# A change to a kernel

A Trainium2 kernel in raw Bass. Each change is traced through the code before it is run; then its result is given, and at the end why.

## The inputs

From the reference program:

~~~python
kernel_name = 'mk_xattn_ffn_d1_seqx_r8_17efa5'
~~~

The reference program's inputs, by name, type and shape:

~~~text
x: float32 [32, 64, 512]
ctx_4096: float32 [32, 64, 512]
L0_xattn_Wq: float32 [64, 64]
L0_xattn_bq: float32 [64]
L0_xattn_Wk: float32 [64, 64]
L0_xattn_bk: float32 [64]
L0_xattn_Wv: float32 [64, 64]
L0_xattn_bv: float32 [64]
L0_xattn_Wo: float32 [64, 64]
L0_xattn_bo: float32 [64]
L0_ffn_qweight: int32 [64, 512]
L0_ffn_qzeros: int32 [4, 64]
L0_ffn_scales: float16 [4, 512]
L0_ffn_g_idx: int32 [512]
L0_ffn_bias: float16 [512]
~~~

## The kernel

This version passes the check below. Parts that the changes do not touch are left out, as marked.

~~~python
from contextlib import ExitStack
import concourse.bass as bass
from concourse import mybir
F32 = mybir.dt.float32
BF16 = mybir.dt.bfloat16
F16 = mybir.dt.float16
I32 = mybir.dt.int32
ALU = mybir.AluOpType
ACT = mybir.ActivationFunctionType
AX = mybir.AxisListType
P = 128
B, C, T = 32, 64, 512
H, WIN = 8, 16
HD = C // H
HH = H // 2
PAIRS = 2
NB = 2 * PAIRS
STEPS = B // NB
QB = 16
KB = 32
NU = T // QB
LEFT = WIN // 2
TP = (NU - 1) * QB + KB
OCT = 8
NQ = NU // 4
NO = NU // OCT
CELLS = OCT * NB
SLOTS = 8
GROUPS, IN_F, OUT_F = 4, 512, 512
NIB = 8
KC = IN_F // P
EPS = 1e-5
MASKED = -1e30
SUM_LAG, NORM_LAG = 2, 3
TURN_LAG, REST_LAG, VALUE_LAG, TAKE_LAG = 4, 5, 6, 7
S_BANKS = 2
ENDING = 5
WARM = 2
LAST_ON_BANK = {0: 6, 1: 7}
class Step:
    def __init__(self, i, k):
        self.i, self.k = i, k
        self.par = k % 2
    def after(self, per, event=0):
        return self.i * (2 * per) + (self.k * per + event + 1)
    def before(self, per):
        return self.i * (2 * per) + self.k * per
    def shift(self, d):
        return Step(self.i, self.k + d)
def run_steps(eng, step, ending):
    step(Step(0, 0), False, False, True, True)
    step(Step(0, 1), False, True, True, True)
    for k in range(2, STEPS - 1):
        step(Step(0, k), True, True, True, True)
    step(Step(0, STEPS - 1), True, True, True, False, range(ENDING))
    ending(Step(0, STEPS - 1), Step(0, STEPS - 2))
def lagged(s, lag, cur, done, at):
    if s >= lag:
        return [(at, s - lag)] if cur else []
    return [(at.shift(-1), s - lag + SLOTS)] if done else []
def lagged_octet(s, lag, cur, done, at):
    return [(st, k // 2) for st, k in lagged(s, lag, cur, done, at) if k % 2 == 0]
def build(nc, x, ctx_in, wq, bq, wk, bk, wv, bv, wo, bo, qweight, qzeros, scales, g_idx, bias, out):
# ... lines 64 to 66 left out
    with ExitStack() as es:
        def sb(name, shape, dt=F32):
            return es.enter_context(nc.sbuf_tensor(name, shape, dt))
        def ps(name):
            return es.enter_context(nc.psum_tensor(name, [P, 512], F32))
        def sem(name):
            return es.enter_context(nc.semaphore(name))
# ... lines 74 to 77 left out
        rstd, shift, rstd2, shift2 = (sb(name, [P, PAIRS]) for name in ("rstd", "shift", "rstd2", "shift2"))
# ... lines 79 to 86 left out
        v_parts = [sb(f"v_parts{i}", [P, 2, 2 * NU * KB], F16) for i in range(2)]
        v_diag = sb("v_diag", [P, 2, NU, H, NB, HD], F16)
        row_max = sb("row_max", [P, S_BANKS, 16], BF16)
        probs = sb("probs", [P, NU // OCT, OCT, NB, KB])
        row_sum = sb("row_sum", [P, 2, CELLS])
        half_sum = sb("half_sum", [P, CELLS, KB // 2])
        inv_sum = sb("inv_sum", [P, 2, CELLS])
        pt = sb("pt", [P, 2, 2, 4, P], F16)
        att = [sb(f"att{i}", [P, NQ, 2, 64]) for i in range(2)]
        xr_sb = sb("xr_sb", [P, PAIRS, T])
        x1s = [sb(f"x1{i}", [P, PAIRS, T]) for i in range(2)]
        stats2 = sb("stats2", [P, PAIRS, 6])
        mean_var2 = sb("mean_var2", [P, PAIRS, 2])
        minus_half = sb("minus_half", [P, PAIRS])
        gate = sb("gate", [P, 1])
        shift_i = sb("shift_i", [P, 1], I32)
        x2 = sb("x2", [P, PAIRS, T])
        x2t = sb("x2t", [P, PAIRS, 2 * KC * P], F16)
        ff16 = sb("ff16", [P, PAIRS, T], F16)
        wq_t = sb("wq_t", [P, P])
        wk_t = sb("wk_t", [P, P])
        wv_t = sb("wv_t", [P, P])
        wo_t = sb("wo_t", [P, 4, P])
        biases = sb("biases", [P, 5])
        bq_sb, bk_sb, bo_sb, bv_sb = biases[:, 0:1], biases[:, 1:2], biases[:, 2:3], biases[:, 3:5]
# ... lines 112 to 123 left out
        def carve(n, dt):
            taken[0] += 2 * n
            return scratch[:, taken[0] - 2 * n:taken[0]].bitcast(dt)
        part_i, part_f = carve(4, I32), carve(4, F32)
        col_i, col_f = carve(P, I32), carve(P, F32)
        ahead, before, beyond = carve(KB, F32), carve(KB, F32), carve(KB, F32)
# ... lines 130 to 133 left out
        s_pair = es.enter_context(nc.psum_tensor("ps_s", [P, 2, 512], F32))
        t_pair = es.enter_context(nc.psum_tensor("ps_t", [P, 2, 512], F32))
        ps_s = [s_pair[:, i, :] for i in range(S_BANKS)]
        ps_t = [t_pair[:, i, :] for i in range(2)]
        ps_o = es.enter_context(nc.psum_tensor("ps_o", [P, 2, 512], F32))
# ... lines 139 to 160 left out
        xr_in = sem("xr_in")
# ... lines 162 to 166 left out
        x1_stats = sem("x1_stats")
# ... lines 168 to 197 left out
        valued = sem("valued")
        att_ready = sem("att_ready")
        wo_done = sem("wo_done")
        x1_ready = sem("x1_ready")
        x2_ready = sem("x2_ready")
        ft_main = sem("ft_main")
        ft_done = sem("ft_done")
        ft_out = sem("ft_out")
        ff_done = sem("ff_done")
        ff_out = sem("ff_out")
        ff_biased = sem("ff_biased")
        out_ready = sem("out_ready")
        last_var = sem("last_var")
        last_rstd = sem("last_rstd")
        N_FFN_LOADS = 3
        N_BIAS_LOADS = 4
        N_LATE_LOADS = 2
        SPREAD = 16 * H
        K_SPREAD = 16 * 2 * PAIRS
        def x_row(at, view):
            if isinstance(at.i, int):
                return view[2 * at.i + at.k]
            return view[bass.ds(at.i * 2 + at.k, 1), :, :, :].rearrange("n p q t -> (n p) q t")
        def bank_of_probs(k):
            return probs[:, k // 2, 4 * (k % 2):4 * (k % 2) + 4, :, :].rearrange("p u b w -> p (u b w)")
        def q_bank(at, pr):
            return ps_o[:, 0, :] if at.k == 0 and pr == 1 else ps_m[0][:, :]
        def k_bank(at, pr):
            return ps_o[:, 1, :] if at.k == 0 and pr == 1 else ps_m[1][:, :]
        def bias_halves(eng, tile, vector):
            for b in range(2):
                eng.dma_start(tile[b * C:(b + 1) * C, :], vector.rearrange("(h c) -> c h", c=HD).unsqueeze(2),
                              allow_slow_non_contiguous=True).then_inc(biases_in, 16)
        def spread_k(eng, at, pr):
            eng.wait_ge(k_rest, at.after(2, pr))
            if at.k < 2:
                eng.wait_ge(k_zeroed, at.k + 1)
            else:
                eng.wait_ge(scored, at.shift(-1).before(8))
            for b in range(2):
                rows = slice(b * C, (b + 1) * C)
                eng.dma_start(k_diag[at.par][rows, pr, b, :, LEFT:LEFT + T], k_parts[rows, :, pr, :]
                              ).then_inc(k_spread, 16)
        def zeros_of_q(half):
            return q_diag[:, half, :, :, :].rearrange("p u h t -> p (u h t)").bitcast(F32)
        def zeros_of_k(par):
            return k_diag[par][:, :, :, :, :].rearrange("p q b a t -> p (q b a t)").bitcast(F32)
        def is_last(at):
            return at.k == STEPS - 1
        def turn_bank(at, q):
            return (ps_s if is_last(at) and q >= 6 else ps_t)[q % 2]
        def value_banks(at, o):
            return t_pair if is_last(at) and o == NO - 1 else ps_o
        def pt_of(at, q):
            if is_last(at) and q >= 6:
                return xn[:, q % 2, :].bitcast(F16).rearrange("p (a u c) -> p a u c", a=2, c=P)
            return pt[:, q % 2, :, :, :]
        def out_bank(at, pr):
            return (ps_s if is_last(at) else ps_m)[pr]
        def x1_of(at, pr):
            return (x_sb if is_last(at) else x1s[at.par])[:, pr, :]
        def x2_of(at, pr):
            return v_parts[1 - at.par][:, pr, 0:2 * T].bitcast(F32) if is_last(at) else x2[:, pr, :]
        def x2t_of(at, pr):
            return c_sb[:, pr, :].bitcast(F16) if is_last(at) else x2t[:, pr, :]
        def ff_of(at, pr):
            return k32[:, pr * T // 2:(pr + 1) * T // 2].bitcast(F16) if is_last(at) else ff16[:, pr, :]
        def of_head(at, o, h):
            rows = slice(h * NB * HD, (h + 1) * NB * HD)
            return (att[at.par][rows, 2 * o:2 * o + 2, :, :].rearrange("p q f (u t) -> p (q f u) t", t=QB),
                    value_banks(at, o)[rows, :, :].rearrange("p q (a h t) -> p (q a) h t", h=HH, t=QB)[:, :, h, :])
        block = es.enter_context(nc.Block())
        @block.sync
        def _(sp):
            def load_x(at):
                if at.k > 0:
                    sp.wait_ge(xn_ready, at.before(2))
                sp.dma_start(x_sb[:, :, :], x_row(at, x_v)).then_inc(x_in, 16)
            def load_c(at):
                if at.k > 0:
                    sp.wait_ge(k_done, at.before(2))
                    sp.wait_ge(v_done, at.before(2))
                sp.dma_start(c_sb[:, :, :], x_row(at, ctx_v)).then_inc(c_in, 16)
            def load_residual(at):
                if at.k > 0:
                    sp.wait_ge(x1_ready, at.before(2))
                sp.dma_start(xr_sb[:, :, :], x_row(at, x_v)).then_inc(xr_in, 16)
            def store(at, pr):
                sp.wait_ge(out_ready, at.after(2, pr))
                sp.dma_start(x_row(at, out_v)[:, pr, :], x1_of(at, pr)).then_inc(stored[pr], 16)
            def spread_q(at, half):
                sp.wait_ge(q_rest, at.after(2, 1))
                if at.k == 0:
                    sp.wait_ge(q_zeroed[half], 1)
                else:
                    sp.wait_ge(scored, at.shift(-1).after(8, 4 * half + 3))
                for h in range(H):
                    sp.dma_start(q_diag[h:P:H, half, :, h, :],
                                 q_parts[h:P:H, half, :, :, :].rearrange("p q a (u t) -> p (q a u) t", t=QB)
                                 ).then_inc(q_spread[half], 16)
            def step(at, done2, done, cur, nxt):
                more = at.k + 2 < STEPS
                for s in range(SLOTS):
# ... lines 301 to 315 left out
            def twice(w):
                return w.unsqueeze(0).broadcast_to([2, C, w.shape[1]])
# ... lines 318 to 337 left out
            load_c(Step(0, 1))
            sp.dma_start(bo_sb, twice(bo.unsqueeze(1))).then_inc(late_in, 16)
            sp.dma_start(bias_sb[:, :], bias.unsqueeze(0).broadcast_to([P, OUT_F])).then_inc(late_in, 16)
            for k in range(STEPS):
# ... lines 342 to 345 left out
            for pr in range(PAIRS):
                sp.wait_ge(stored[pr], 16 * STEPS)
        @block.gpsimd
        def _(pool):
# ... lines 350 to 356 left out
            def root(at, mv, var_done, rs, sh, rs_done):
                pool.wait_ge(var_done, at.after(4, 3))
                pool.tensor_tensor(rs[:, :], mv[:, :, 1], minus_half[:, :], ALU.pow).then_inc(rs_done, 1)
                pool.wait_ge(rs_done, at.after(2, 0))
                pool.tensor_tensor(sh[:, :], mv[:, :, 0], rs[:, :], ALU.mult).then_inc(rs_done, 1)
            def rest_of_q(at, pr):
                pool.wait_ge(q_out, at.after(2, pr))
                pool.tensor_tensor(q_parts[:, :, pr, 1, :], q32[:, :].rearrange("p (f t) -> p f t", f=2),
                                   q_parts[:, :, pr, 0, :], ALU.subtract).then_inc(q_rest, 1)
            def rest_of_k(at, pr):
                pool.wait_ge(k_out, at.after(2, pr))
                pool.tensor_tensor(k_parts[:, 1, pr, :], k32[:, :], k_parts[:, 0, pr, :],
                                   ALU.subtract).then_inc(k_rest, 1)
            def outputs(at, pr):
                if at.k == 0 and pr == 0:
                    pool.wait_ge(late_in, 16 * N_LATE_LOADS)
                pool.wait_ge(ff_out, at.after(2, pr))
                pool.tensor_tensor(ff_of(at, pr), ff_of(at, pr), bias_sb[:, :], ALU.add).then_inc(ff_biased, 1)
                pool.wait_ge(ff_biased, at.after(2, pr))
                pool.tensor_tensor(x1_of(at, pr), x1_of(at, pr), ff_of(at, pr), ALU.add).then_inc(out_ready, 1)
            def half_sums(at, o):
                pool.wait_ge(exped, at.after(8, 2 * o + 1))
                if at.k > 0 or o > 0:
                    pool.wait_ge(summed, at.before(NO) + o)
                src = probs[:, o, :, :, :].rearrange("p u b w -> p (u b) w")
                pool.tensor_tensor(half_sum[:, :, :], src[:, :, 0:KB // 2], src[:, :, KB // 2:KB],
                                   ALU.add).then_inc(halved, 1)
            def normalise(at, o):
                pool.wait_ge(inverted, at.after(NO, o))
                src = probs[:, o, :, :, :].rearrange("p u b w -> p (u b) w")
                pool.tensor_tensor(src, src, inv_sum[:, o % 2, :].unsqueeze(2).broadcast_to([P, CELLS, KB]),
                                   ALU.mult).then_inc(normed, 1)
            def step(at, done2, done, cur, nxt, slots=range(SLOTS)):
                for s in slots:
                    if cur and not done and s == 2:
                        root(at.shift(1), mean_var, x_var, rstd, shift, x_rstd)
                    if cur and s == 6 and at.k + 2 < STEPS:
                        root(at.shift(2), mean_var, x_var, rstd, shift, x_rstd)
                    for st, o in lagged_octet(s, SUM_LAG, cur, done, at):
                        half_sums(st, o)
                    for st, o in lagged_octet(s, NORM_LAG, cur, done, at):
                        normalise(st, o)
                    if done2 and s == (6 if nxt else 4):
                        outputs(at.shift(-2), 0)
                        outputs(at.shift(-2), 1)
                    if done and s == 7:
                        root(at.shift(-1), mean_var2, x1_var, rstd2, shift2, x1_rstd)
                    if nxt and s in (3, 4):
                        rest_of_q(at.shift(1), s - 3)
                    if nxt and s in (4, 5):
                        rest_of_k(at.shift(1), s - 4)
            def root_of_last(pr):
                pool.wait_ge(last_var, 3 * (pr + 1))
                one = slice(pr, pr + 1)
                pool.tensor_tensor(rstd2[:, one], mean_var2[:, pr, 1:2], minus_half[:, one], ALU.pow).then_inc(last_rstd, 1)
                pool.wait_ge(last_rstd, 2 * pr + 1)
                pool.tensor_tensor(shift2[:, one], mean_var2[:, pr, 0:1], rstd2[:, one], ALU.mult).then_inc(last_rstd, 1)
            def ending(last, prev):
                normalise(last, 1)
                half_sums(last, 2)
                normalise(last, 2)
                half_sums(last, 3)
                normalise(last, 3)
                root(prev, mean_var2, x1_var, rstd2, shift2, x1_rstd)
                pool.wait_ge(x2_ready, prev.after(2, 1))
                root_of_last(0)
                root_of_last(1)
# ... lines 424 to 429 left out
        def _(act):
            def normed_rows(pr, src, dst, rs, sh, ready):
                act.activation(dst, src, ACT.Identity, scale=rs[:, pr:pr + 1],
                               bias=sh[:, pr:pr + 1]).then_inc(ready, 1)
            def norm_x(at):
                act.wait_ge(x_rstd, at.after(2, 1))
                act.wait_ge(q_done, at.before(2))
                for pr in range(PAIRS):
                    normed_rows(pr, x_sb[:, pr, :], xn[:, pr, :], rstd, shift, xn_ready)
            def norm_x1(at, pr):
                if is_last(at):
                    act.wait_ge(last_rstd, 2 * (pr + 1))
                    act.wait_ge(v_diag_ready, at.shift(-1).after(2, 1))
                else:
                    act.wait_ge(x1_rstd, at.after(2, 1))
                    if at.k > 0:
                        act.wait_ge(ft_done, at.shift(-1).after(2, pr))
                normed_rows(pr, x1_of(at, pr), x2_of(at, pr), rstd2, shift2, x2_ready)
            def lay_out(tile, n, rows, b):
                return act.activation(tile[rows, b * C:(b + 1) * C], w_rows[rows, n, :], ACT.Copy)
# ... lines 450 to 459 left out
            def weight_turned(n, tile):
                act.wait_ge(w_turned, n + 1)
                src, dst = (ps_s + ps_t)[n][:, 0:P], tile[:, :]
                if n < 2:
                    src = src.rearrange("p (b h c) -> p b h c", b=2, c=HD)
                    dst = dst.rearrange("p (b c h) -> p b h c", b=2, c=HD)
                act.activation(dst, src, ACT.Copy).then_inc(wt_copied, 1)
# ... lines 467 to 474 left out
            def q_taken_out(at, pr):
                act.wait_ge(q_done, at.after(2, pr))
                if at.k == 0:
                    act.activation(q_parts[:, :, pr, 0, :], q_bank(at, pr).rearrange("p (f t) -> p f t", f=2),
                                   ACT.Identity, bias=bq_sb[:, 0:1]).then_inc(q_out, 1)
                    return
                act.wait_ge(q_rest, at.before(2) + pr)
                if at.k > 0 and pr == 0:
                    for half in range(2):
                        act.wait_ge(q_spread[half], at.before(SPREAD))
                act.activation(q32[:, :], ps_m[0][:, :], ACT.Identity, bias=bq_sb[:, 0:1])
                act.activation(q_parts[:, :, pr, 0, :], ps_m[0][:, :].rearrange("p (f t) -> p f t", f=2), ACT.Identity,
                               bias=bq_sb[:, 0:1]).then_inc(q_out, 1)
            def k_taken_out(at, pr):
                act.wait_ge(k_done, at.after(2, pr))
                if at.k == 0:
                    act.activation(k_parts[:, 0, pr, :], k_bank(at, pr), ACT.Identity,
                                   bias=bk_sb[:, 0:1]).then_inc(k_out, 1)
                    return
                act.wait_ge(k_rest, at.before(2) + pr)
                act.activation(k32[:, :], ps_m[1][:, :], ACT.Identity, bias=bk_sb[:, 0:1])
                if at.k > 0 and pr == 0:
                    act.wait_ge(k_spread, at.before(K_SPREAD))
                act.activation(k_parts[:, 0, pr, :], ps_m[1][:, :], ACT.Identity,
                               bias=bk_sb[:, 0:1]).then_inc(k_out, 1)
            def v_half_out(at, half):
                act.wait_ge(v_done, at.after(2, half))
                act.wait_ge(vt_ready, at.before(2))
                act.activation(v_pairs[:, 0, LEFT:LEFT + T, half], ps_m[half][:, :], ACT.Identity,
                               bias=bv_sb[:, half:half + 1]).then_inc(v_out, 1)
            def exp_bank(at, k):
                act.wait_ge(shifted, at.after(8, k))
                if at.k > 0:
                    act.wait_ge(turned, at.shift(-1).after(8, 2 * (k // 2) + 1))
                act.activation(bank_of_probs(k),
                               ps_s[k % S_BANKS][:, :], ACT.Exp, scale=float(HD) ** -0.5).then_inc(exped, 1)
            def window_bank(at, k):
                act.wait_ge(exped, at.after(8, k))
                act.activation(ps_s[k % S_BANKS][:, :].rearrange("p (c w) -> p c w", w=KB),
                               window[:, :].unsqueeze(1).broadcast_to([P, 16, KB]),
                               ACT.Copy).then_inc(windowed, 1)
            def main_of_probs(at, q):
                act.wait_ge(turned, at.after(8, q))
                if (at.k > 0 or q >= 2) and not (is_last(at) and q >= 6):
                    act.wait_ge(valued, at.before(8) + q - 1)
                act.activation(pt_of(at, q)[:, 0, :, :],
                               turn_bank(at, q)[:, :].rearrange("p (u c) -> p u c", c=P), ACT.Copy).then_inc(p_main, 1)
            def take_out(at, o):
                act.wait_ge(valued, at.after(8, 2 * o + 1))
                if o == 0 and at.k > 1:
                    act.wait_ge(wo_done, at.shift(-1).before(2))
                for h in range(HH):
                    op = act.activation(*of_head(at, o, h), ACT.Copy)
                op.then_inc(att_ready, 1)
            def main_of_x2t(at, pr):
                act.wait_ge(ft_done, at.after(2, pr))
                if at.k > 0 and not is_last(at):
                    act.wait_ge(ff_done, at.shift(-1).after(2, pr))
                act.activation(x2t_of(at, pr)[:, 0:T], out_bank(at, pr)[:, :], ACT.Copy).then_inc(ft_main, 1)
            def ffn_out(at, pr):
                act.wait_ge(ff_done, at.after(2, pr))
                if is_last(at):
                    act.wait_ge(k_rest, at.after(2, 1))
                elif at.k > 0:
                    act.wait_ge(out_ready, at.shift(-1).after(2, pr))
                act.activation(ff_of(at, pr), out_bank(at, pr)[:, :], ACT.Copy).then_inc(ff_out, 1)
            def step(at, done2, done, cur, nxt, slots=range(SLOTS)):
                for s in slots:
                    if done2 and s == 1:
# ... lines 544 to 556 left out
                        exp_bank(at, s)
                    for st, o in lagged_octet(s, TAKE_LAG, cur, done, at):
                        take_out(st, o)
                    for st, q in lagged(s, TURN_LAG, cur, done, at):
                        main_of_probs(st, q)
                    if cur:
                        window_bank(at, s)
                    if done and s == 7:
                        norm_x1(at.shift(-1), 0)
                        norm_x1(at.shift(-1), 1)
            def ending(last, prev):
                exp_bank(last, 5)
                take_out(prev, 3)
                main_of_probs(last, 1)
                window_bank(last, 5)
                exp_bank(last, 6)
                main_of_probs(last, 2)
                exp_bank(last, 7)
                main_of_probs(last, 3)
                take_out(last, 0)
                main_of_probs(last, 4)
                take_out(last, 1)
                main_of_probs(last, 5)
                main_of_probs(last, 6)
                main_of_probs(last, 7)
                norm_x1(prev, 0)
                norm_x1(prev, 1)
                take_out(last, 2)
                main_of_x2t(prev, 0)
                main_of_x2t(prev, 1)
                take_out(last, 3)
                norm_x1(last, 0)
                ffn_out(prev, 0)
                main_of_x2t(last, 0)
                norm_x1(last, 1)
                ffn_out(prev, 1)
                main_of_x2t(last, 1)
                ffn_out(last, 0)
                ffn_out(last, 1)
            act.wait_ge(biases_in, 16 * N_BIAS_LOADS)
            for pr in range(PAIRS):
                q_taken_out(Step(0, 0), pr)
            weight_turned(2, wv_t)
# ... lines 600 to 620 left out
        def _(dve):
            counts = {}
            def in_order(signal, *instructions):
                for instruction in instructions:
                    counts[signal.name] = counts.get(signal.name, 0) + 1
                    instruction.then_inc(signal, 1)
                dve.wait_ge(signal, counts[signal.name])
            def statistics(pr, src, st, stats_done):
                dve.bn_stats(st[:, pr, :], src[:, pr, :]).then_inc(stats_done, 1)
            def aggregate(at, st, stats_done, mv, var_done):
                dve.wait_ge(stats_done, at.after(2, 1))
                if at.k == 0:
                    dve.wait_ge(warmed, 1)
                dve.memset(gate[:, :], 0.0)
                for pr in range(PAIRS):
                    dve.bn_aggr(mv[:, pr, :], st[:, pr, :]).then_inc(var_done, 1)
                dve.wait_ge(var_done, at.after(4, 1))
                dve.tensor_scalar(mv[:, :, 0], mv[:, :, 0], -1.0, None, ALU.mult).then_inc(var_done, 1)
                dve.tensor_scalar(mv[:, :, 1], mv[:, :, 1], EPS, None, ALU.add).then_inc(var_done, 1)
            def moments_x(at):
                dve.wait_ge(x_in, at.before(16) + 16)
                for pr in range(PAIRS):
                    statistics(pr, x_sb, stats, x_stats)
                aggregate(at, stats, x_stats, mean_var, x_var)
            def rest_of_first_q(pr):
                dve.wait_ge(q_out, pr + 1)
                dve.scalar_tensor_tensor(q_parts[:, :, pr, 1, :],
                                         q_bank(Step(0, 0), pr).rearrange("p (f t) -> p f t", f=2), bq_sb[:, 0:1],
                                         q_parts[:, :, pr, 0, :], ALU.add, ALU.subtract).then_inc(q_rest, 1)
            def rest_of_first_k(pr):
                dve.wait_ge(k_out, pr + 1)
                dve.scalar_tensor_tensor(k_parts[:, 1, pr, :], k_bank(Step(0, 0), pr), bk_sb[:, 0:1],
                                         k_parts[:, 0, pr, :], ALU.add, ALU.subtract).then_inc(k_rest, 1)
            def rest_of_v(at, half):
                dve.wait_ge(v_out, at.after(2, half))
                dve.scalar_tensor_tensor(v_pairs[:, 1, LEFT:LEFT + T, half], ps_m[half][:, :],
                                         bv_sb[:, half:half + 1], v_pairs[:, 0, LEFT:LEFT + T, half],
                                         ALU.add, ALU.subtract).then_inc(v_rest, 1)
            def turn_v(at, part):
                dve.wait_ge(v_rest if part else v_out, at.after(2, 1))
                keys = v_pairs[:, part, :, :].rearrange("p t e -> p (t e)").bitcast(I32)
                src = bass.AP(keys.tensor, keys.offset, [keys.ap[0], [QB, NU], [1, KB]])
                dst = v_parts[at.par][:, part, :].bitcast(I32).rearrange("p (u c) -> p u c", c=KB)
                dve.transpose(dst, src).then_inc(vt_ready, 1)
            def v_diagonals(at, part, batches):
                if batches[0] == 0:
                    dve.wait_ge(vt_ready, at.after(2, 1))
                    dve.wait_ge(valued, at.before(8) - (4 if part == 0 and at.k else 0))
                blocks = slice(part * NU // 2, (part + 1) * NU // 2)
                src = v_parts[at.par][:, :, :].rearrange("p a (u h c) -> p a u h c", h=H, c=HD)[:, :, blocks]
                for b in batches:
                    op = dve.tensor_scalar(v_diag[:, :, blocks, :, b, :], src, batch_of_row[:, b:b + 1], None, ALU.mult)
                if batches[-1] == NB - 1:
                    op.then_inc(v_diag_ready, 1)
            def maxima(at, k):
                dve.wait_ge(scored, at.after(8, k))
                dve.tensor_reduce(row_max[:, k % S_BANKS, :],
                                  ps_s[k % S_BANKS][:, :].rearrange("p (c w) -> p c w", w=KB),
                                  AX.X, ALU.max).then_inc(maxed, 1)
            def invert(at, o):
                dve.wait_ge(halved, at.after(NO, o))
                dve.tensor_reduce(row_sum[:, o % 2, :], half_sum[:, :, :], AX.X, ALU.add).then_inc(summed, 1)
                dve.wait_ge(summed, at.after(NO, o))
                if at.k > 0 or o >= 2:
                    dve.wait_ge(normed, at.before(NO) + o - 1)
                dve.reciprocal(inv_sum[:, o % 2, :], row_sum[:, o % 2, :]).then_inc(inverted, 1)
            def rest_of_probs(at, q):
                dve.wait_ge(p_main, at.after(8, q))
                dve.tensor_tensor(pt_of(at, q)[:, 1, :, :], turn_bank(at, q)[:, :].rearrange("p (u c) -> p u c", c=P),
                                  pt_of(at, q)[:, 0, :, :], ALU.subtract).then_inc(p_rest, 1)
            def residual(at, pr):
                if at.k == 0 and pr == 0:
                    dve.wait_ge(late_in, 16 * N_LATE_LOADS)
                if pr == 0:
                    dve.wait_ge(xr_in, at.before(16) + 16)
                dve.wait_ge(wo_done, at.after(2, pr))
                if not is_last(at):
                    if at.k > 1:
                        dve.wait_ge(stored[pr], at.shift(-1).before(16))
                dve.scalar_tensor_tensor(x1_of(at, pr), out_bank(at, pr)[:, :], bo_sb[:, 0:1], xr_sb[:, pr, :],
                                         ALU.add, ALU.add).then_inc(x1_ready, 1)
            def moments_x1(at, pr):
                dve.wait_ge(x1_ready, at.after(2, pr))
                statistics(pr, x1s[at.par], stats2, x1_stats)
                if pr == PAIRS - 1:
                    aggregate(at, stats2, x1_stats, mean_var2, x1_var)
            def rest_of_x2t(at, pr):
                dve.wait_ge(ft_main, at.after(2, pr))
                dve.tensor_tensor(x2t_of(at, pr)[:, T:2 * T], out_bank(at, pr)[:, :], x2t_of(at, pr)[:, 0:T],
                                  ALU.subtract).then_inc(ft_out, 1)
            def outputs(at, pr):
                if at.k == STEPS - 2 and pr == 0:
                    dve.wait_ge(out_ready, at.before(2))
                dve.wait_ge(ff_out, at.after(2, pr))
                dve.tensor_tensor(ff_of(at, pr), ff_of(at, pr), bias_sb[:, :], ALU.add).then_inc(ff_biased, 1)
                dve.wait_ge(ff_biased, at.after(2, pr))
                dve.tensor_tensor(x1_of(at, pr), x1_of(at, pr), ff_of(at, pr), ALU.add).then_inc(out_ready, 1)
            def group_tables():
                dve.wait_ge(ffn_in, 16 * N_FFN_LOADS)
                zi = z_i[0:GROUPS, :].rearrange("g (w j) -> g w j", j=NIB)
                g, neg = g_f[0:GROUPS, :], gneg_f[0:GROUPS, :]
                in_order(tables, *(dve.tensor_scalar(zi[:, :, j], z_in[0:GROUPS, :], 4 * j, 15,
                                                     ALU.logical_shift_right, ALU.bitwise_and)
                                   for j in range(NIB)),
# ... lines 725 to 731 left out
            def dequantise(c):
                if c == 0:
                    dve.wait_ge(words_in, 16 * KC)
                in_order(dequant, dve.tensor_tensor(words[c], words[c],
                                                    shift_i[:, 0:1].broadcast_to([P, OUT_F]),
                                                    ALU.logical_shift_right))
                in_order(dequant, dve.tensor_scalar(words[c], words[c], 15, None, ALU.bitwise_and))
                dve.wait_ge(spread, 2 * c + 1)
                in_order(dequant, dve.tensor_tensor(lev_h, words[c], ps_t[c % 2][:, :], ALU.subtract))
                dve.wait_ge(spread, 2 * c + 2)
                in_order(dequant, dve.tensor_tensor(w_ffn[:, c, :], lev_h, ps_o[:, c % 2, :], ALU.mult))
            def step(at, done2, done, cur, nxt, slots=range(SLOTS)):
                for s in slots:
                    if cur:
# ... lines 746 to 762 left out
                        turn_v(at, 1)
                    if cur and s in (2, 4):
                        v_diagonals(at, 0, range(s - 2, s))
                    if done and s in (6, 7):
                        residual(at.shift(-1), s - 6)
                        moments_x1(at.shift(-1), s - 6)
                    if nxt and s == 7:
                        turn_v(at.shift(1), 0)
                    for st, o in lagged_octet(s, SUM_LAG, cur, done, at):
                        invert(st, o)
                    for st, q in lagged(s, REST_LAG, cur, done, at):
                        rest_of_probs(st, q)
            def moments_of_last(last, prev, pr):
                dve.wait_ge(x1_ready, last.after(2, pr))
                dve.bn_stats(stats2[:, pr, :], x1_of(last, pr)).then_inc(x1_stats, 1)
                dve.wait_ge(x1_stats, last.after(2, pr))
                dve.wait_ge(x1_rstd, prev.after(2, 1))
                dve.memset(gate[:, :], 0.0)
                dve.bn_aggr(mean_var2[:, pr, :], stats2[:, pr, :]).then_inc(last_var, 1)
                dve.wait_ge(last_var, 3 * pr + 1)
                dve.tensor_scalar(mean_var2[:, pr, 0:1], mean_var2[:, pr, 0:1], -1.0, None, ALU.mult).then_inc(last_var, 1)
                dve.tensor_scalar(mean_var2[:, pr, 1:2], mean_var2[:, pr, 1:2], EPS, None, ALU.add).then_inc(last_var, 1)
            def ending(last, prev):
                maxima(last, 5)
                rest_of_probs(last, 0)
                v_diagonals(last, 1, range(0, 2))
                maxima(last, 6)
                rest_of_probs(last, 1)
                invert(last, 2)
                residual(prev, 0)
                v_diagonals(last, 1, range(2, 3))
                maxima(last, 7)
                rest_of_probs(last, 2)
                moments_x1(prev, 0)
                invert(last, 3)
                rest_of_probs(last, 3)
                residual(prev, 1)
                moments_x1(prev, 1)
                rest_of_probs(last, 4)
                v_diagonals(last, 1, range(3, 4))
                rest_of_probs(last, 5)
                rest_of_probs(last, 6)
                rest_of_probs(last, 7)
                rest_of_x2t(prev, 0)
                rest_of_x2t(prev, 1)
                for pr in range(PAIRS):
                    residual(last, pr)
                    moments_of_last(last, prev, pr)
                rest_of_x2t(last, 0)
                outputs(prev, 0)
                rest_of_x2t(last, 1)
                outputs(prev, 1)
                outputs(last, 0)
                outputs(last, 1)
            first = Step(0, 0)
            dve.wait_ge(iotas, 2)
            in_order(consts, dve.tensor_scalar(part_i[:, 1:2], part_i[:, 0:1], QB - 1, None, ALU.bitwise_and),
                     dve.tensor_scalar(part_i[:, 2:3], part_i[:, 0:1], 3, H - 1, ALU.logical_shift_right,
                                       ALU.bitwise_and),
                     dve.tensor_scalar(part_i[:, 3:4], part_i[:, 0:1], 5, None, ALU.logical_shift_right),
# ... lines 823 to 851 left out
        def _(pe):
            def turn_weight(bank, n, tile):
                return pe.transpose(bank[:, n * P:(n + 1) * P], tile, ident[:, :])
            def idle_products():
                pe.matmul(ps_o[:, 0, :].rearrange("p (n c) -> p n c", c=P), ident[:, :],
                          ident[:, :].unsqueeze(1).broadcast_to([P, 4, P]), start=True, stop=True)
            def turn_first(n, tile):
                pe.wait_ge(laid, n + 1)
                turn_weight((ps_s + ps_t)[n], 0, tile).then_inc(w_turned, 1)
            pe.wait_ge(ident_ready, 1)
            for _ in range(WARM):
# ... lines 863 to 866 left out
            def spread_groups(c):
# ... lines 868 to 878 left out
                if c > 1:
                    pe.wait_ge(dequant, 4 * c - 4)
                pe.matmul(ps_o[:, c % 2, :], hot, s_h[0:GROUPS, :], start=True, stop=True).then_inc(spread, 1)
            def bank_free(at, pr):
                if at.k > 0:
                    pe.wait_ge(v_rest, at.shift(-1).after(2, pr))
                if at.k > 2:
                    pe.wait_ge(ff_out, at.shift(-3).after(2, pr))
            def project_q(at, pr):
                pe.wait_ge(xn_ready, at.after(2, pr))
                if pr == 0:
                    bank_free(at, 0)
                elif at.k > 0:
                    pe.wait_ge(q_out, at.after(2, 0))
                pe.matmul(q_bank(at, pr), wq_t[:, :], xn[:, pr, :], start=True, stop=True).then_inc(q_done, 1)
            def project_k(at, pr):
                if pr == 0:
                    pe.wait_ge(c_in, at.before(16) + 16)
                    bank_free(at, 1)
                elif at.k > 0:
                    pe.wait_ge(k_out, at.after(2, 0))
                pe.matmul(k_bank(at, pr), wk_t[:, :], c_sb[:, pr, :], start=True, stop=True).then_inc(k_done, 1)
            def project_v(at, half):
                if at.k > 0:
                    pe.wait_ge(k_out if half else q_out, at.after(2, 1))
                else:
                    pe.wait_ge(k_rest if half else q_rest, 1)
                for pr in range(PAIRS):
                    last = pe.matmul(ps_m[half][pr * 64:pr * 64 + 64, :], wv_t[:, half * 64:half * 64 + 64],
                                     c_sb[:, pr, :], start=True, stop=True)
                last.then_inc(v_done, 1)
            def scores(at, k):
                bank = ps_s[k % S_BANKS]
                if k == 0:
                    pe.wait_ge(k_spread, at.before(K_SPREAD) + K_SPREAD)
                if k in (0, 4):
                    pe.wait_ge(q_spread[k // 4], at.before(SPREAD) + SPREAD)
                if k >= S_BANKS:
                    pe.wait_ge(windowed, at.after(8, k - S_BANKS))
                elif at.k > 0:
                    pe.wait_ge(windowed, at.shift(-1).after(8, LAST_ON_BANK[k]))
                for u in range(4):
                    blk = 4 * k + u
                    for pr in range(PAIRS):
                        cell = (u * PAIRS + pr) * 2 * KB
                        for qp, kp in ((0, 0), (0, 1), (1, 0)):
                            last = pe.matmul(bank[:, cell:cell + 2 * KB].rearrange("p (b w) -> p b w", b=2),
                                             q_diag[:, k // 4, (pr * 2 + qp) * NU // 2 + blk % (NU // 2), :, :]
                                             .rearrange("p h t -> p (h t)"),
                                             k_diag[at.par][:, pr, :, kp, blk * QB:blk * QB + KB],
                                             start=False, stop=False, skip_group_check=True)
                last.then_inc(scored, 1)
            def shift_scores(at, k):
                pe.wait_ge(maxed, at.after(8, k))
                pe.matmul(ps_s[k % S_BANKS][:, :].rearrange("p (c w) -> p c w", w=KB), minus_ident[:, :],
                          row_max[:, k % S_BANKS, :].unsqueeze(2).broadcast_to([P, 16, KB]),
                          start=False, stop=True, skip_group_check=True).then_inc(shifted, 1)
            def turn_probs(at, q):
                pe.wait_ge(normed, at.after(NO, q // 2))
                if is_last(at) and q >= 6:
                    pe.wait_ge(exped, at.after(8, q))
                elif at.k > 0 or q >= 2:
                    pe.wait_ge(p_rest, at.before(8) + q - 1)
                else:
                    pe.wait_ge(dequant, 4 * KC - 1 - 4 * (1 - q))
                for j in range(4):
                    last = pe.transpose(turn_bank(at, q)[:, j * P:(j + 1) * P],
                                        probs[:, q // 2, 4 * (q % 2) + j, :, :].rearrange("p b w -> p (b w)"),
                                        ident[:, :])
                last.then_inc(turned, 1)
            def values(at, q):
                if q in (0, NQ // 2):
                    pe.wait_ge(v_diag_ready, at.after(2, q // (NQ // 2)))
                pe.wait_ge(p_rest, at.after(8, q))
                if (at.k > 0 or q >= 2) and not (is_last(at) and q >= 6):
                    pe.wait_ge(att_ready, at.before(NO) + q // 2)
                elif q == 0:
                    pe.wait_ge(dequant, 4 * KC)
                for half in range(2):
                    for j in range(4):
                        cell = (half * 4 + j) * 64
                        terms = ((0, 0), (0, 1), (1, 0))
                        for n, (vp, pp) in enumerate(terms):
                            last = pe.matmul(value_banks(at, q // 2)[:, q % 2, cell:cell + 64],
                                             v_diag[:, vp, 4 * q + j, half * HH:(half + 1) * HH, :, :]
                                             .rearrange("p h b c -> p (h b c)"),
                                             pt_of(at, q)[:, pp, j, half * 64:half * 64 + 64],
                                             start=n == 0, stop=n == len(terms) - 1)
                last.then_inc(valued, 1)
            def project_out(at, pr, nxt, quads=range(NQ)):
                pe.wait_ge(att_ready, at.after(NO, quads[-1] // 2))
                if is_last(at):
                    pe.wait_ge(p_rest, at.after(8, 6 + pr))
                elif nxt:
                    pe.wait_ge(v_rest, at.shift(2).after(2, pr))
                else:
                    pe.wait_ge(ff_out, at.shift(-1).after(2, pr))
                some = slice(quads[0], quads[-1] + 1)
                for half in range(2):
                    last = pe.matmul(out_bank(at, pr)[:, quads[0] * 64:(quads[-1] + 1) * 64], wo_t[:, 2 * pr + half, :],
                                     att[at.par][:, some, half, :], start=half == 0, stop=half == 1)
                if quads[-1] == NQ - 1:
                    last.then_inc(wo_done, 1)
            def turn_x2(at, pr):
                pe.wait_ge(x2_ready, at.after(2, pr))
                for c in range(KC):
                    last = pe.transpose(out_bank(at, pr)[:, c * P:(c + 1) * P], x2_of(at, pr)[:, c * P:(c + 1) * P], ident[:, :])
                last.then_inc(ft_done, 1)
            def feed_forward(at, pr):
                pe.wait_ge(ft_out, at.after(2, pr))
                for n in range(2 * KC):
                    last = pe.matmul(out_bank(at, pr)[:, :], x2t_of(at, pr)[:, n * P:(n + 1) * P], w_ffn[:, n % KC, :],
                                     start=n == 0, stop=n == 2 * KC - 1)
                last.then_inc(ff_done, 1)
            def step(at, done2, done, cur, nxt, slots=range(SLOTS)):
                for s in slots:
                    if cur and not done and s in (1, 2):
# ... lines 996 to 1011 left out
                    if nxt and s in (2, 3):
                        project_q(at.shift(1), s - 2)
                    if nxt and s in (3, 4):
                        project_k(at.shift(1), s - 3)
                    if nxt and s in (4, 5):
                        project_v(at.shift(1), s - 4)
                    if done and s in (5, 6):
                        project_out(at.shift(-1), s - 5, nxt)
            def ending(last, prev):
                values(prev, 7)
                shift_scores(last, 5)
                turn_probs(last, 1)
                scores(last, 6)
                project_out(prev, 0, False)
                project_out(prev, 1, False)
                values(last, 0)
                shift_scores(last, 6)
                turn_probs(last, 2)
                scores(last, 7)
                values(last, 1)
                shift_scores(last, 7)
                turn_probs(last, 3)
                values(last, 2)
                turn_probs(last, 4)
                values(last, 3)
                turn_probs(last, 5)
                turn_probs(last, 6)
                turn_probs(last, 7)
                values(last, 4)
                values(last, 5)
                turn_x2(prev, 0)
                turn_x2(prev, 1)
                values(last, 6)
                values(last, 7)
                for pr in range(PAIRS):
                    project_out(last, pr, False, range(0, 6))
                    project_out(last, pr, False, range(6, NQ))
                feed_forward(prev, 0)
                turn_x2(last, 0)
                feed_forward(prev, 1)
                turn_x2(last, 1)
                feed_forward(last, 0)
                feed_forward(last, 1)
            first = Step(0, 0)
            pe.wait_ge(wt_copied, 2)
            for pr in range(PAIRS):
                project_q(first, pr)
            turn_first(2, wv_in)
            for pr in range(PAIRS):
# ... lines 1061 to 1077 left out
_INS = ['x', 'ctx_4096', 'L0_xattn_Wq', 'L0_xattn_bq', 'L0_xattn_Wk', 'L0_xattn_bk', 'L0_xattn_Wv', 'L0_xattn_bv',
        'L0_xattn_Wo', 'L0_xattn_bo', 'L0_ffn_qweight', 'L0_ffn_qzeros', 'L0_ffn_scales', 'L0_ffn_g_idx',
        'L0_ffn_bias']
def kernel(**inputs):
# ... lines 1082 to 1087 left out
    for name in _INS:
        a = _np.ascontiguousarray(inputs[name])
        arrays[f"in_{name}"] = a
        args.append(nc.dram_tensor(f"in_{name}", a.shape, _mybir.dt.from_np(a.dtype), kind="ExternalInput").ap())
    result = nc.dram_tensor("result", (B, C, T), F32, kind="ExternalOutput").ap()
# ... lines 1093 to 1096 left out
~~~

## The check

Each version is built for the chip and then run in the instruction-level simulator with its race detector on. The run must end, and the outputs must be finite and agree with the reference within bounds. A version can fail by a data race, a semaphore race, a deadlock, NaN or inf, wrong values, a read of memory that it has not written, or a refusal by the build. The simulator fills memory that was never written with NaN and refuses most reads of bytes that still belong to an earlier tile.

## Change 1, to the kernel above

~~~diff
--- before.py
+++ after.py
@@ -37,6 +37,7 @@
 ENDING = 5
 WARM = 2
 LAST_ON_BANK = {0: 6, 1: 7}
+LAST_PARTS = (slice(0, 6 * 64), slice(6 * 64, T))
 class Step:
     def __init__(self, i, k):
         self.i, self.k = i, k
@@ -96,6 +97,7 @@
         xr_sb = sb("xr_sb", [P, PAIRS, T])
         x1s = [sb(f"x1{i}", [P, PAIRS, T]) for i in range(2)]
         stats2 = sb("stats2", [P, PAIRS, 6])
+        last_stats = sb("last_stats", [P, PAIRS, 2, 6])
         mean_var2 = sb("mean_var2", [P, PAIRS, 2])
         minus_half = sb("minus_half", [P, PAIRS])
         gate = sb("gate", [P, 1])
@@ -207,6 +209,9 @@
         ff_out = sem("ff_out")
         ff_biased = sem("ff_biased")
         out_ready = sem("out_ready")
+        last_out = sem("last_out")
+        last_x1 = sem("last_x1")
+        last_moments = sem("last_moments")
         last_var = sem("last_var")
         last_rstd = sem("last_rstd")
         N_FFN_LOADS = 3
@@ -254,6 +259,8 @@
             return pt[:, q % 2, :, :, :]
         def out_bank(at, pr):
             return (ps_s if is_last(at) else ps_m)[pr]
+        def part_bank(pr, part):
+            return (ps_s[pr], ps_o[:, pr, :])[part]
         def x1_of(at, pr):
             return (x_sb if is_last(at) else x1s[at.par])[:, pr, :]
         def x2_of(at, pr):
@@ -396,7 +403,7 @@
                         half_sums(st, o)
                     for st, o in lagged_octet(s, NORM_LAG, cur, done, at):
                         normalise(st, o)
-                    if done2 and s == (6 if nxt else 4):
+                    if done2 and nxt and s == 6:
                         outputs(at.shift(-2), 0)
                         outputs(at.shift(-2), 1)
                     if done and s == 7:
@@ -566,25 +573,25 @@
                         norm_x1(at.shift(-1), 1)
             def ending(last, prev):
                 exp_bank(last, 5)
+                window_bank(last, 5)
                 take_out(prev, 3)
                 main_of_probs(last, 1)
-                window_bank(last, 5)
                 exp_bank(last, 6)
                 main_of_probs(last, 2)
                 exp_bank(last, 7)
+                take_out(last, 0)
                 main_of_probs(last, 3)
-                take_out(last, 0)
                 main_of_probs(last, 4)
                 take_out(last, 1)
                 main_of_probs(last, 5)
                 main_of_probs(last, 6)
                 main_of_probs(last, 7)
                 norm_x1(prev, 0)
+                take_out(last, 2)
                 norm_x1(prev, 1)
-                take_out(last, 2)
                 main_of_x2t(prev, 0)
+                take_out(last, 3)
                 main_of_x2t(prev, 1)
-                take_out(last, 3)
                 norm_x1(last, 0)
                 ffn_out(prev, 0)
                 main_of_x2t(last, 0)
@@ -709,7 +716,7 @@
                 dve.tensor_tensor(x2t_of(at, pr)[:, T:2 * T], out_bank(at, pr)[:, :], x2t_of(at, pr)[:, 0:T],
                                   ALU.subtract).then_inc(ft_out, 1)
             def outputs(at, pr):
-                if at.k == STEPS - 2 and pr == 0:
+                if at.k == STEPS - 3 and pr == 0:
                     dve.wait_ge(out_ready, at.before(2))
                 dve.wait_ge(ff_out, at.after(2, pr))
                 dve.tensor_tensor(ff_of(at, pr), ff_of(at, pr), bias_sb[:, :], ALU.add).then_inc(ff_biased, 1)
@@ -772,13 +779,20 @@
                         invert(st, o)
                     for st, q in lagged(s, REST_LAG, cur, done, at):
                         rest_of_probs(st, q)
-            def moments_of_last(last, prev, pr):
-                dve.wait_ge(x1_ready, last.after(2, pr))
-                dve.bn_stats(stats2[:, pr, :], x1_of(last, pr)).then_inc(x1_stats, 1)
-                dve.wait_ge(x1_stats, last.after(2, pr))
+            def residual_of_last(last, pr, part):
+                cols = LAST_PARTS[part]
+                if pr == 0 and part == 0:
+                    dve.wait_ge(xr_in, last.before(16) + 16)
+                dve.wait_ge(last_out, 2 * part + pr + 1)
+                dve.scalar_tensor_tensor(x1_of(last, pr)[:, cols], part_bank(pr, part)[:, cols], bo_sb[:, 0:1],
+                                         xr_sb[:, pr, cols], ALU.add, ALU.add).then_inc(last_x1, 1)
+                dve.wait_ge(last_x1, 2 * part + pr + 1)
+                dve.bn_stats(last_stats[:, pr, part, :], x1_of(last, pr)[:, cols]).then_inc(last_moments, 1)
+            def moments_of_last(prev, pr):
+                dve.wait_ge(last_moments, 3 + pr)
                 dve.wait_ge(x1_rstd, prev.after(2, 1))
                 dve.memset(gate[:, :], 0.0)
-                dve.bn_aggr(mean_var2[:, pr, :], stats2[:, pr, :]).then_inc(last_var, 1)
+                dve.bn_aggr(mean_var2[:, pr, :], last_stats[:, pr, :, :].rearrange("p a s -> p (a s)")).then_inc(last_var, 1)
                 dve.wait_ge(last_var, 3 * pr + 1)
                 dve.tensor_scalar(mean_var2[:, pr, 0:1], mean_var2[:, pr, 0:1], -1.0, None, ALU.mult).then_inc(last_var, 1)
                 dve.tensor_scalar(mean_var2[:, pr, 1:2], mean_var2[:, pr, 1:2], EPS, None, ALU.add).then_inc(last_var, 1)
@@ -789,25 +803,28 @@
                 maxima(last, 6)
                 rest_of_probs(last, 1)
                 invert(last, 2)
-                residual(prev, 0)
-                v_diagonals(last, 1, range(2, 3))
                 maxima(last, 7)
                 rest_of_probs(last, 2)
-                moments_x1(prev, 0)
+                v_diagonals(last, 1, range(2, NB))
                 invert(last, 3)
                 rest_of_probs(last, 3)
+                residual(prev, 0)
+                moments_x1(prev, 0)
+                rest_of_probs(last, 4)
                 residual(prev, 1)
                 moments_x1(prev, 1)
-                rest_of_probs(last, 4)
-                v_diagonals(last, 1, range(3, 4))
                 rest_of_probs(last, 5)
                 rest_of_probs(last, 6)
                 rest_of_probs(last, 7)
+                outputs(prev.shift(-1), 0)
                 rest_of_x2t(prev, 0)
+                outputs(prev.shift(-1), 1)
+                for part in range(2):
+                    for pr in range(PAIRS):
+                        residual_of_last(last, pr, part)
+                        if part == 1:
+                            moments_of_last(prev, pr)
                 rest_of_x2t(prev, 1)
-                for pr in range(PAIRS):
-                    residual(last, pr)
-                    moments_of_last(last, prev, pr)
                 rest_of_x2t(last, 0)
                 outputs(prev, 0)
                 rest_of_x2t(last, 1)
@@ -975,10 +992,10 @@
                     pe.wait_ge(ff_out, at.shift(-1).after(2, pr))
                 some = slice(quads[0], quads[-1] + 1)
                 for half in range(2):
-                    last = pe.matmul(out_bank(at, pr)[:, quads[0] * 64:(quads[-1] + 1) * 64], wo_t[:, 2 * pr + half, :],
+                    bank = part_bank(pr, quads[0] // 6) if is_last(at) else out_bank(at, pr)
+                    last = pe.matmul(bank[:, quads[0] * 64:(quads[-1] + 1) * 64], wo_t[:, 2 * pr + half, :],
                                      att[at.par][:, some, half, :], start=half == 0, stop=half == 1)
-                if quads[-1] == NQ - 1:
-                    last.then_inc(wo_done, 1)
+                last.then_inc(last_out if is_last(at) else wo_done, 1)
             def turn_x2(at, pr):
                 pe.wait_ge(x2_ready, at.after(2, pr))
                 for c in range(KC):
@@ -1022,17 +1039,17 @@
                 shift_scores(last, 5)
                 turn_probs(last, 1)
                 scores(last, 6)
-                project_out(prev, 0, False)
-                project_out(prev, 1, False)
                 values(last, 0)
                 shift_scores(last, 6)
                 turn_probs(last, 2)
                 scores(last, 7)
                 values(last, 1)
                 shift_scores(last, 7)
+                project_out(prev, 0, False)
                 turn_probs(last, 3)
                 values(last, 2)
                 turn_probs(last, 4)
+                project_out(prev, 1, False)
                 values(last, 3)
                 turn_probs(last, 5)
                 turn_probs(last, 6)
@@ -1040,12 +1057,12 @@
                 values(last, 4)
                 values(last, 5)
                 turn_x2(prev, 0)
-                turn_x2(prev, 1)
                 values(last, 6)
                 values(last, 7)
-                for pr in range(PAIRS):
-                    project_out(last, pr, False, range(0, 6))
-                    project_out(last, pr, False, range(6, NQ))
+                for quads in (range(0, 6), range(6, NQ)):
+                    for pr in range(PAIRS):
+                        project_out(last, pr, False, quads)
+                turn_x2(prev, 1)
                 feed_forward(prev, 0)
                 turn_x2(last, 0)
                 feed_forward(prev, 1)
~~~

### Trace

1. The diff in order.
   - `LAST_PARTS`: columns 0:384 and 384:512.
   - New SBUF `last_stats` [P,2,2,6]; new semaphores `last_out`, `last_x1`, `last_moments`; `part_bank` gives `ps_s[pr]` or `ps_o[:, pr, :]`.
   - Pool no longer runs `outputs` when `nxt` is false.
   - ACT ending: `window_bank(last, 5)` and `take_out` of 0, 2, 3 move.
   - DVE: the handover wait moves to k = STEPS-3; `residual_of_last` and a new `moments_of_last` appear; the ending is reordered and gains `outputs(prev.shift(-1), pr)`.
   - PE: `project_out` writes `part_bank` on the last step and increments `last_out`; the ending is reordered.

2. Handover of outputs. STEPS = 8. Pool now does steps 0 to 4, since step 7 is the only one with `nxt` false; `out_ready` and `ff_biased` reach 10. DVE does steps 5, 6, 7. Could increments of two engines mix? `if at.k == STEPS - 3 and pr == 0: dve.wait_ge(out_ready, at.before(2))` waits for 10 before DVE's first `ff_biased` increment. Pool's tenth `out_ready` follows its own wait on `ff_biased` 10. DVE then gives 11 to 16. Each value has one owner.

3. Buffers of step 5: `ff16` and `x1s[1]`. Could ACT overwrite `ff16` early? `ffn_out(prev, 0)` waits `out_ready` 11 and `ffn_out(prev, 1)` waits 12, which DVE now supplies. `residual(prev)` writes `x1s[0]` after `stored[pr]` 80 (five stores, steps 0 to 4), so it does not touch `x1s[1]`. The last step uses `x_sb`. `bias_sb` is covered for DVE by its `late_in` wait in `residual(Step 0)`.

4. Removed signals. `x1_ready`, `x1_stats` and `wo_done` no longer get 15 and 16. Printed waits reach only x1_ready 14 (`load_residual`, at most k = 7), `wo_done` 12 in `take_out(last, 0)` and 14 in `residual(prev, 1)`, and `x1_stats` 14 in `aggregate(prev)`. `project_out(prev)` covers all eight quads in one call, so its unconditional increment still gives one per pair: 13, 14.

5. New counts. PE calls are (part 0, pr 0), (0,1), (1,0), (1,1), so `last_out` is 1, 2, 3, 4. DVE waits `2 * part + pr + 1` in the same order. `last_x1` has the same counts, waited for before each `bn_stats`. `last_moments` becomes 1..4; aggregation of pr 0 waits 3 and of pr 1 waits 4, so both parts of each pair are written. `last_var` is 3 after pr 0, then 4 (the wait), 5, 6; `root_of_last` waits 3 and 6.

6. Are moments of 384 and 128 columns combined correctly? Both six-value records are contiguous, so the rearrange yields 12 values. Equal weighting would be wrong. The Trainium skill does not say what the record holds; in the usual form of this statistic each record carries count, mean and scaled variance for two subsets, and aggregation weights by count. A small uncertainty remains. Every operand is fp32 SBUF.

7. `ps_o` as a projection bank. Values of last, octets 0 to 2, use `ps_o`; octet 3 uses `t_pair`. `project_out(last, pr, False, range(0, 6))` waits `att_ready` 28+3 = 31, after `take_out(last, 2)`, the last reader of `ps_o`. The part 1 call waits 32. So its `start=True` in `ps_o` clears bits of finished groups only. Does DVE collide with PE? DVE reads `ps_s[0]` after count 1 while PE writes `ps_s[1]`, then `ps_o` bank 0, then bank 1. Each read follows its own bank's last write. PE then goes to `ps_m[1]`.

8. `ps_s` before and after. Part 0 waits `p_rest` 63 (pr 0) and 64 (pr 1), so turned quads 6 and 7 have been read. `turn_x2(last, pr)` rewrites `ps_s[pr]` after `x2_ready` 15+pr, which follows `last_rstd`, `last_var`, `last_moments`, `last_x1`. The same chain covers ACT's full-row read of `x_sb`. The PSUM page's bank-by-bank rule in the Trainium skill is met.

9. Shared statistics. DVE waits `x1_rstd` 14 before overwriting `mean_var2`, with a `gate` memset between. Pool waits `x2_ready` 14 before overwriting `rstd2`. ACT's second norm of prev precedes anything that needs `root_of_last`.

10. Deadlock, first half of the ending. `window_bank(last, 5)` needs only its own `exped`, and lets `scores(last, 7)` pass. PE reaches scores 7 through `values(last, 0)` (p_rest 57, att_ready 28 from `take_out(prev, 3)`), maxed 6 and normed 30. DVE has maxima 7 before rest 2, while PE's `shift_scores(last, 7)` needs only maxima 7 and, before it, rest 1. `take_out(last, 0)` needs valued 58, issued before `turn_probs(last, 3)`. `project_out(prev, 0)` waits att_ready 28 and `ff_out` 11; the second waits `ff_out` 12. Neither needs DVE's new outputs. DVE rest 4 precedes `residual(prev, 1)`: PE's `turn_probs(last, 4)` precedes that projection, and ACT's main 4 needs valued 59, issued before it. `take_out(last, 1)` needs valued 60, after the projection, which waits on nothing later.

11. `v_diagonals(last, 1, range(2, NB))` runs batches 2 and 3 and ends at NB-1, so `v_diag_ready` reaches 16. It precedes `invert(last, 3)` and no instruction it waits for follows it.

12. Deadlock, second half. `turn_x2(prev, 0)` needs x2_ready 13, then ACT takes octet 2 (valued 62, already issued by PE) and norms pair 1. `main_of_x2t(prev, 0)` needs ft_done 13. `take_out(last, 3)` needs valued 64; PE issues values 6 and 7 just after `turn_x2(prev, 0)`. PE's parts need 31 and 32, then `turn_x2(prev, 1)` needs x2_ready 14. DVE's four residuals finish on `last_out` 4, before it waits ft_main 14. ACT waits for ft_done 14 before `norm_x1(last, 0)`; PE has no wait on that norm until `turn_x2(last, 0)`. `feed_forward(prev, 0)` needs ft_out 13, given earlier. No cycle.

13. SP's order in step 7 is left out. If `store(5)` stands before `load_residual(7)`, it needs `out_ready` 12. DVE runs `outputs(prev.shift(-1), 1)` before waiting `xr_in` 128, and those outputs need only `ff_out` 11 and 12. If the load comes first, it needs x1_ready 14, given still earlier. Neither order closes a cycle by the printed lines. ACT's `ffn_out(5)` also lies in left-out lines.

14. Weighing. Growth is 96 bytes per partition and three semaphores. The riskiest new access is the second-part write into `ps_o`, closed by `pe.wait_ge(att_ready, at.after(NO, quads[-1] // 2))`. The remaining doubts are the unequal-count aggregation (wrong values) and the unseen SP order (deadlock). The forecast is a pass.

Verdict before the run: it passes the check (chance of passing: 88 in 100).

### Result

The version passed the check. It also gave the right result on a Trainium2 chip.

## Why change 1 passed

A near version failed with a data race:

~~~text
PsumBankConflict: PSUM bank conflict (core 0): DVE READ(ps_s) and the earlier PE WRITE(ps_s) both use PSUM bank 0, partitions 0-31, and nothing orders them: the earlier instruction is PE instruction #3658 and engine DVE is only synchronized with PE instructions through #3654.
Prior Instruction I-6964 :  PE Matmult out=[dt.float32@ps_s_set+384:[[1024, 128], [1, 128]]] in=[dt.float32@att1_set+832:[[1024, 128], [128, 2], [1, 64]], dt.float32@wo_t_set+128:[[512, 128], [1, 128]]] start_tensor_calc=False stop_tensor_calc=True tile_size=(128, 128) tile_position=(0, 0)  update:S[last_out]++1
[cut]
~~~

From that version to this one:

~~~diff
--- before.py
+++ after.py
@@ -260,4 +260,6 @@
         def out_bank(at, pr):
             return (ps_s if is_last(at) else ps_m)[pr]
+        def part_bank(pr, part):
+            return (ps_s[pr], ps_o[:, pr, :])[part]
         def x1_of(at, pr):
             return (x_sb if is_last(at) else x1s[at.par])[:, pr, :]
@@ -783,5 +785,5 @@
                     dve.wait_ge(xr_in, last.before(16) + 16)
                 dve.wait_ge(last_out, 2 * part + pr + 1)
-                dve.scalar_tensor_tensor(x1_of(last, pr)[:, cols], out_bank(last, pr)[:, cols], bo_sb[:, 0:1],
+                dve.scalar_tensor_tensor(x1_of(last, pr)[:, cols], part_bank(pr, part)[:, cols], bo_sb[:, 0:1],
                                          xr_sb[:, pr, cols], ALU.add, ALU.add).then_inc(last_x1, 1)
                 dve.wait_ge(last_x1, 2 * part + pr + 1)
@@ -991,5 +993,6 @@
                 some = slice(quads[0], quads[-1] + 1)
                 for half in range(2):
-                    last = pe.matmul(out_bank(at, pr)[:, quads[0] * 64:(quads[-1] + 1) * 64], wo_t[:, 2 * pr + half, :],
+                    bank = part_bank(pr, quads[0] // 6) if is_last(at) else out_bank(at, pr)
+                    last = pe.matmul(bank[:, quads[0] * 64:(quads[-1] + 1) * 64], wo_t[:, 2 * pr + half, :],
                                      att[at.par][:, some, half, :], start=half == 0, stop=half == 1)
                 last.then_inc(last_out if is_last(at) else wo_done, 1)
~~~

The place most easily broken is the reuse of `ps_s[pr]` for the last output projection. PE issues part 0 of pairs 0 and 1, then part 1 of both. DVE may read pair 0's part 0 once `last_out` is 1.

In the near version both parts went to `out_bank(at, pr)`, so part 1 of pair 0 wrote columns 384 to 511 of the bank that DVE might still be reading. The message shows this. PE #3658 writes `ps_s_set+384` and updates `last_out`. DVE is synchronized only through #3654. With two matmuls per call, these are the ends of calls three and one, so the read of bank 0 is pair 0's part 0: the read of its part 1 waits for `last_out` 3, which would cover #3658. Disjoint columns do not help: the message reports the whole bank, and the PSUM page of the Trainium skill applies its collision rule per bank and quadrant.

`return (ps_s[pr], ps_o[:, pr, :])[part]` moves part 1 to another bank, and both the matmul and the DVE operand use it. `ps_o` is free by then: last-step octets 0 to 2 use it, octet 3 uses `t_pair`, and `pe.wait_ge(att_ready, at.after(NO, quads[-1] // 2))` waits 31 for part 0 and 32 for part 1, past `take_out(last, 2)`. `turn_x2(last, pr)` rewrites `ps_s[pr]` only after `x2_ready` 15 + pr, which follows DVE's reads.

The trace in hindsight. The forecast was right. Step 7 decided it: it set DVE's reads of `ps_s` against PE's next writes and found `ps_o` free, with step 8 closing the later rewrite of `ps_s`. Step 10 is false where it lists "maxed 6" among semaphore values: `shift_scores(last, 6)` waits `maxed` 63, and 6 is its index `k`; the order argument stands. Step 6 rested on a guess about the statistics record, and the right result in the simulator and on the chip settles that 384 and 128 columns combine within the check's bounds. Step 13 rested on left-out SP lines; the finished runs show no deadlock there. Its "need only `ff_out` 11 and 12" leaves out DVE's wait for `out_ready` 10 before the first of those outputs, which step 2 had named; Pool gives that count before its ending, so the conclusion stands.

To carry over. When a PSUM result is split so that one engine reads the first part while PE still writes the second, check that the two parts lie in different banks or quadrants, since disjoint columns of one bank and quadrant still conflict, and that the new bank's last reader has finished.
